# Pool engine's share of the first sample's phase split: ordering against earlier Pool work and the counts its consumers wait for

A Trainium2 kernel in raw Bass, reviewed for correctness before it was run.

## The reference

~~~python
import numpy as np
import jax
import jax.numpy as jnp
def _softmax(x, axis=-1):
    return jax.nn.softmax(x, axis=axis)
def _gelu(x):
    return jax.nn.gelu(x, approximate=True)
def _silu(x):
    return jax.nn.silu(x)
def _sigmoid(x):
    return jax.nn.sigmoid(x)
def _layernorm(x, axis=-1, eps=1e-05):
    m = jnp.mean(x, axis=axis, keepdims=True)
    v = jnp.var(x, axis=axis, keepdims=True)
    return (x - m) / jnp.sqrt(v + eps)
def _scatter_add(tgt, idx, src, axis=0):
    return tgt.at[idx].add(src)
def _segment_sum(src, seg, n):
    return jax.ops.segment_sum(src, seg, n)
kernel_name = 'mk_cond_resid_d2_seqx_r2_8d22db'
def setup_inputs(seed: int=0):
    np.random.seed(seed)
    _w = jnp.asarray
    def _rec_inputs():
        import jax
        import jax.numpy as jnp
        _rk = jax.random.key(seed)
        x = -0.000125 + 0.9999 * jax.random.normal(jax.random.fold_in(_rk, 1), (64, 128, 2048), jnp.float32)
        _lenS = 128 - jax.random.randint(jax.random.fold_in(_rk, 7), (64,), 0, max(1, 128 // 4) + 1, jnp.int32)
        _lenS2 = 128 - jax.random.randint(jax.random.fold_in(_rk, 8), (64,), 0, max(1, 128 // 4) + 1, jnp.int32)
        cond_128 = 0.0061147 + 1.02565 * jax.random.normal(jax.random.fold_in(_rk, 11), (64, 128), jnp.float32)
        fside_S_0 = -0.022604 + 0.987366 * jax.random.normal(jax.random.fold_in(_rk, 12), (128,), jnp.float32)
        return (x, cond_128, fside_S_0)
    x, cond_128, fside_S_0 = _rec_inputs()
    def _L0_cond_setup():
        import jax, jax.numpy as jnp
        import numpy as np
        from jax import lax
        N, C_IN, L = (32, 128, 2048)
        C_OUT, K, GROUPS = (128, 9, 4)
        C_DIM, PAD, STRIDE = (128, 4, 1)
        key = jax.random.key(seed)
        k1, k2, k3, k4, k5 = jax.random.split(key, 5)
        x = jax.random.normal(k1, (N, C_IN, L), dtype=jnp.float32)
        c = jax.random.normal(k2, (N, C_DIM), dtype=jnp.float32)
        weight = jax.random.normal(k3, (C_OUT, C_IN // GROUPS, K), dtype=jnp.float32)
        c_weight = jax.random.normal(k4, (C_OUT, C_DIM), dtype=jnp.float32)
        bias = jax.random.normal(k5, (C_OUT,), dtype=jnp.float32)
        return {'x': x, 'c': c, 'weight': weight, 'c_weight': c_weight, 'bias': bias}
    _L0_cond_all = _L0_cond_setup()
    _L0_cond_in = {k: v for k, v in _L0_cond_all.items() if k in ('weight', 'c_weight')}
    del _L0_cond_all
    def _L1_cond_setup():
        import jax, jax.numpy as jnp
        import numpy as np
        K = 8
        T = 1.0
        D_EMBD = 128
        IN_C = 128
        OUT_C = 128
        BS = 32
        H = 2048
        HID = 128
        key = jax.random.key(seed)
        ks = jax.random.split(key, 10)
        s = lambda fan_in: 1.0 / np.sqrt(fan_in)
        return {'x': jax.random.normal(ks[0], (BS, IN_C, H), dtype=jnp.float32), 'embedding': jax.random.normal(ks[1], (BS, D_EMBD), dtype=jnp.float32), 'W0': jax.random.normal(ks[2], (D_EMBD, HID), dtype=jnp.float32) * s(D_EMBD), 'b0': jnp.zeros((HID,), dtype=jnp.float32), 'W1': jax.random.normal(ks[3], (HID, HID), dtype=jnp.float32) * s(HID), 'b1': jnp.zeros((HID,), dtype=jnp.float32), 'W2': jax.random.normal(ks[4], (HID, K), dtype=jnp.float32) * s(HID), 'b2': jnp.zeros((K,), dtype=jnp.float32), 'weight': jax.random.normal(ks[5], (K, OUT_C, IN_C, 1), dtype=jnp.float32) * s(IN_C), 'bias_k': jax.random.normal(ks[6], (K, OUT_C), dtype=jnp.float32) * 0.1}
    _L1_cond_all = _L1_cond_setup()
    _L1_cond_in = {k: v for k, v in _L1_cond_all.items() if k in ('W0', 'b0', 'W1', 'b1', 'W2', 'b2', 'weight', 'bias_k')}
    del _L1_cond_all
    return {'x': x, 'cond_128': cond_128, 'fside_S_0': fside_S_0, 'L0_cond_weight': _L0_cond_in['weight'], 'L0_cond_c_weight': _L0_cond_in['c_weight'], 'L1_cond_W0': _L1_cond_in['W0'], 'L1_cond_b0': _L1_cond_in['b0'], 'L1_cond_W1': _L1_cond_in['W1'], 'L1_cond_b1': _L1_cond_in['b1'], 'L1_cond_W2': _L1_cond_in['W2'], 'L1_cond_b2': _L1_cond_in['b2'], 'L1_cond_weight': _L1_cond_in['weight'], 'L1_cond_bias_k': _L1_cond_in['bias_k']}
def reference(x, cond_128, fside_S_0, L0_cond_weight, L0_cond_c_weight, L1_cond_W0, L1_cond_b0, L1_cond_W1, L1_cond_b1, L1_cond_W2, L1_cond_b2, L1_cond_weight, L1_cond_bias_k):
    import jax
    import jax.numpy as jnp
    def _L0_cond_ref(x, c, weight, c_weight, bias):
        import jax, jax.numpy as jnp
        import numpy as np
        from jax import lax
        N, C_IN, L = (32, 128, 2048)
        C_OUT, K, GROUPS = (128, 9, 4)
        C_DIM, PAD, STRIDE = (128, 4, 1)
        out = lax.conv_general_dilated(x, weight, window_strides=(STRIDE,), padding=[(PAD, PAD)], dimension_numbers=('NCH', 'OIH', 'NCH'), feature_group_count=GROUPS)
        ctx = jnp.einsum('nd,od->no', c, c_weight)
        out = out + ctx[:, :, None] + bias[None, :, None]
        return out
    def _L1_cond_ref(x, embedding, W0, b0, W1, b1, W2, b2, weight, bias_k):
        import jax, jax.numpy as jnp
        import numpy as np
        K = 8
        T = 1.0
        D_EMBD = 128
        IN_C = 128
        OUT_C = 128
        BS = 32
        H = 2048
        HID = 128
        h = jax.nn.gelu(embedding @ W0 + b0, approximate=False)
        h = jax.nn.gelu(h @ W1 + b1, approximate=False)
        att = jax.nn.softmax((h @ W2 + b2) / T, axis=-1)
        agg_w = jnp.einsum('bk,koi->boi', att, weight[..., 0])
        agg_b = att @ bias_k
        out = jnp.einsum('boi,bih->boh', agg_w, x) + agg_b[:, :, None]
        return out
    x = x + _L0_cond_ref(x, cond_128, L0_cond_weight, L0_cond_c_weight, fside_S_0)
    x = x + _L1_cond_ref(x, cond_128, L1_cond_W0, L1_cond_b0, L1_cond_W1, L1_cond_b1, L1_cond_W2, L1_cond_b2, L1_cond_weight, L1_cond_bias_k)
    return x
_drawn_inputs = setup_inputs
def setup_inputs(seed=0):
    import zlib
    import numpy as np
    out = dict(_drawn_inputs(seed))
    spreads = {'L1_cond_b0': (0.0, 0.627), 'L1_cond_b1': (0.0, 0.436), 'L1_cond_b2': (0.0, 0.348)}
    factors = {'L1_cond_bias_k': 33.446}
    for name, (base, spread) in spreads.items():
        noise = np.random.default_rng([zlib.crc32(name.encode()), seed]).standard_normal(out[name].shape)
        drawn = base * np.exp(spread * noise) if base else spread * noise
        out[name] = jnp.asarray(drawn.astype(out[name].dtype))
    for name, factor in factors.items():
        out[name] = (out[name] * factor).astype(out[name].dtype)
    return out
~~~

## The kernel before

This version failed with a data race:

~~~text
RaceCondition: Serialization hazard (Pool instruction with Q7 core 6 reading SBUF partitions 96-111 then Pool instruction with Q7 core 0 reading SBUF partitions 96-111): the earlier instruction is Pool instruction #7 and engine Pool is only synchronized with Pool instructions through #5 when the current instruction issues; two Q7 cores both reading, or both writing, the same 16 SBUF partitions at the same time can corrupt data and hang the Pool engine (seen on trn2 hardware). Make the Pool engine wait for the earlier instruction's completion before it issues the current one.
Earlier instruction:
I-2396 :  PL TensorScalarAffineSelect out=[dt.float32@ident_set:[[128, 128], [1, 128]]] in=[R[Pool_val_1065353216_2397], dt.float32@ident_set:[[128, 128], [1, 128]]] base=0 pattern=[[-1, 128]] channel_multiplier=1 compare_op=AluOpType.not_equal fill_value=nan  update:S[ident_made]++1
Current instruction:
I-2406 :  PL TensorCopy wait:S[x_loaded0]>=16 out=[dt.float32@x_cv0_set+3072:[[4096, 32], [1, 512]]] in=[dt.float32@x_in0_set+196608:[[2048, 32], [4, 512]]] 
~~~

~~~python
from contextlib import ExitStack
import concourse.bass as bass
from concourse import mybir
F32 = mybir.dt.float32
F32R = mybir.dt.float32r
ALU = mybir.AluOpType
ACT = mybir.ActivationFunctionType
AX = mybir.AxisListType
P = 128
PH = 4
U = 4
Q = 32
DMA = 16
AHEAD = 7
ACT_PHASES = 1
def after(sample, lag):
    n, k = sample
    return n + (k + lag) // U, (k + lag) % U
def number(sample):
    n, k = sample
    return n * U + k
def done(sample, each=1, lag=0):
    n, k = sample
    return n * (U * each) + (k + 1 + lag) * each
def buf(sample):
    return sample[1] % 2
def uses(sample):
    n, k = sample
    return n * (U // 2) + k // 2
def pair_buf(sample):
    return sample[1] // 2
def at_least(eng, sem, value):
    if isinstance(value, int) and value <= 0:
        return
    eng.wait_ge(sem, value)
def cond_resid_kernel(nc, x, cond, bias, conv_w, ctx_w, w0, b0, w1, b1, w2, b2, mix_w, mix_b, out):
    NS, C, T = x.shape
    CG, K = conv_w.shape[1:]
    G = C // CG
    NK = mix_b.shape[0]
    N = T // PH
    PAD = K // 2
    ROUNDS = NS // U
    PC = NK + 2
    assert C == P and CG == Q and G == PH and N == 512 and K <= 2 * PH + 1 and NS % U == 0
    with ExitStack() as stack:
        def sb(name, shape, dt=F32):
            return stack.enter_context(nc.sbuf_tensor(name, shape, dt))
        def sem(name):
            return stack.enter_context(nc.semaphore(name))
        def two(make, name, *args):
            return [make(f"{name}{k}", *args) for k in range(2)]
        x_in = two(sb, "x_in", [P, T])
        x_ph = two(sb, "x_ph", [P, PH, 2, N])
        x_cv = two(sb, "x_cv", [P, G, 2, N])
        x_hi = two(sb, "x_hi", [P, G, N + 2], F32R)
        x_lo = two(sb, "x_lo", [P, G, N + 2], F32R)
        y_st = two(sb, "y_st", [P, N])
        y_in = two(sb, "y_in", [P, PH, N])
        y_hi = sb("y_hi", [P, PH, N], F32R)
        y_lo = sb("y_lo", [P, PH, N], F32R)
        z_out = two(sb, "z_out", [P, T])
        par = two(sb, "par", [P, PC])
        mix_prod = sb("mix_prod", [P, NK, P])
        mix_sum_f = sb("mix_sum_f", [P, P])
        mix_f = sb("mix_f", [P, P])
        mix_hi = two(sb, "mix_hi", [P, P], F32R)
        mix_lo = two(sb, "mix_lo", [P, P], F32R)
        cw_hi = sb("cw_hi", [P, G, 3, P], F32R)
        cw_lo = sb("cw_lo", [P, G, 3, P], F32R)
        cw_f = z_out[0][:, 0:G * 3 * P].rearrange("p (g b o) -> p g b o", g=G, b=3)
        cw_rep = z_out[1][:, 0:K * P].rearrange("o (k q c) -> o k q c", k=K, q=PH)
        cw_nat = z_out[1][:, K * P:K * P + CG * K].rearrange("o (c k) -> o c k", k=K)
        ctxw_nat = sb("ctxw_nat", [P, P])
        cond_nat = sb("cond_nat", [NS, P])
        cond_t = sb("cond_t", [P, NS])
        ctxw_t = sb("ctxw_t", [P, P])
        w0_sb = sb("w0_sb", [P, P])
        w1_sb = sb("w1_sb", [P, P])
        w2_sb = sb("w2_sb", [P, NK])
        b2_sb = sb("b2_sb", [1, NK])
        cols = sb("cols", [P, 3])
        mixb_sb = sb("mixb_sb", [NK, P])
        mixw_nat = y_in[0][:, 0:2, :].rearrange("o q n -> o (q n)").rearrange("o (k i) -> o k i", k=NK)
        mixw_t = sb("mixw_t", [P, NK, P])
        h1 = sb("h1", [P, NS])
        h2 = sb("h2", [P, NS])
        ident = sb("ident", [P, P])
        ones = sb("ones", [NS, P])
        logit = sb("logit", [NS, NK])
        top = sb("top", [NS, 1])
        ntop = sb("ntop", [NS, 1])
        expd = sb("expd", [NS, NK])
        total = sb("total", [NS, 1])
        inv = sb("inv", [NS, 1])
        att = sb("att", [NS, NK])
        mixb_t = sb("mixb_t", [P, NK])
        aggb_prod = mix_prod[:, :, :].rearrange("p k o -> p (k o)")[:, 0:NS * NK].rearrange("p (s k) -> p s k", k=NK)
        att_diag = sb("att_diag", [NS, NS, NK])
        table = sb("table", [P, NS, PC])
        ps = stack.enter_context(nc.psum_tensor("ps", [P, 8, 512], F32))
        y_ps = ps[:, 0:G, :]
        z_ps = ps[:, G:G + PH, :]
        halves = [(slice(0, N // 2), z_ps), (slice(N // 2, N), y_ps)]
        weights_loaded = sem("weights_loaded")
        conv_w_loaded = sem("conv_w_loaded")
        ident_made = sem("ident_made")
        consts_made = sem("consts_made")
        cw_cleared = sem("cw_cleared")
        halos_cleared = sem("halos_cleared")
        taps_spread = sem("taps_spread")
        taps_turned = sem("taps_turned")
        taps_placed_act = sem("taps_placed_act")
        taps_placed_dve = sem("taps_placed_dve")
        conv_w_ready = sem("conv_w_ready")
        cond_turned = sem("cond_turned")
        cond_copied = sem("cond_copied")
        mixw_turned = sem("mixw_turned")
        mixw_copied = sem("mixw_copied")
        mlp_mm = sem("mlp_mm")
        mlp_act = sem("mlp_act")
        soft = sem("soft")
        ctx_mm = sem("ctx_mm")
        att_mm = sem("att_mm")
        table_made = sem("table_made")
        x0_by_dve = sem("x0_by_dve")
        x0_by_pool = sem("x0_by_pool")
        x_loaded = two(sem, "x_loaded")
        x_split_ph = sem("x_split_ph")
        x_moved = two(sem, "x_moved")
        x_hi_made = sem("x_hi_made")
        x_lo_made = sem("x_lo_made")
        y_ready = sem("y_ready")
        y_out_act = sem("y_out_act")
        y_out_dve = sem("y_out_dve")
        y_moved = two(sem, "y_moved")
        y_hi_made = sem("y_hi_made")
        y_lo_made = sem("y_lo_made")
        par_made = sem("par_made")
        prod_made = sem("prod_made")
        mix_sum = sem("mix_sum")
        mix_hi_made = sem("mix_hi_made")
        mix_made = sem("mix_made")
        z_ready = sem("z_ready")
        z_read = sem("z_read")
        z_stored = two(sem, "z_stored")
        def exists(sample):
            n, _ = sample
            return not isinstance(n, int) or 0 <= n < ROUNDS
        def is_last(s):
            return isinstance(s[0], int) and number(s) == NS - 1
        def pipeline(eng, slot):
            last = ROUNDS - (AHEAD + U - 1) // U
            for k in range(U):
                slot((0, k))
            with eng.Fori(1, last) as n:
                for k in range(U):
                    slot((n, k))
            for s in range(U * last, NS + 2):
                slot((s // U, s % U))
        block = stack.enter_context(nc.Block())
        @block.sync
        def _(sp):
            def ahead(*values):
                for v in values:
                    if not isinstance(v, int):
                        sp.compute_val(v)
                return values
            def load(s):
                if not exists(s):
                    return
                b, split = ahead(number(s), done(s, lag=-2))
                at_least(sp, x_split_ph, split)
                sp.dma_start(x_in[buf(s)][:, :], x[b, :, :]).then_inc(x_loaded[buf(s)], DMA)
            def move_x(s, phases, first=0):
                if not exists(s):
                    return
                b = pair_buf(s)
                split, low = ahead(done(s, lag=1), done(s, lag=-3))
                sp.wait_ge(x_split_ph, split)
                at_least(sp, x_lo_made, low)
                for p in phases:
                    for g in range(G):
                        sp.dma_start(x_cv[b][Q * p:Q * p + Q, g, first:2, :],
                                     x_ph[b][Q * g:Q * g + Q, p, first:2, :]).then_inc(x_moved[b], DMA)
            def move_y(s):
                if not exists(s):
                    return
                taken, low = ahead(done(s, G, lag=-1) + 1, done(s, lag=-2))
                sp.wait_ge(y_out_act, taken)
                at_least(sp, y_lo_made, low)
                for r in range(PH):
                    sp.dma_start(y_in[buf(s)][0:Q, r, :],
                                 y_st[buf(s)][Q * r:Q * r + Q, :]).then_inc(y_moved[buf(s)], DMA)
            def store(s):
                if not exists(s):
                    return
                if is_last(s):
                    for h, (cols_h, _) in enumerate(halves):
                        sp.wait_ge(z_read, done(s, lag=-1) + h + 1)
                        t = slice(PH * cols_h.start, PH * cols_h.stop)
                        sp.dma_start(out[number(s), :, t], z_out[buf(s)][:, t]).then_inc(z_stored[buf(s)], DMA)
                    return
                b, read = ahead(number(s), done(s))
                sp.wait_ge(z_read, read)
                sp.dma_start(out[b, :, :], z_out[buf(s)][:, :]).then_inc(z_stored[buf(s)], DMA)
            sp.dma_start(cw_nat[:, :, :], conv_w[:, :, :]).then_inc(conv_w_loaded, DMA)
            load((0, 0))
            load((0, 1))
            for to, of in (
                (cond_nat[:, :], cond[:, :]),
                (ctxw_nat[:, :], ctx_w[:, :]),
                (w0_sb[:, :], w0[:, :]),
                (w1_sb[:, :], w1[:, :]),
                (w2_sb[:, :], w2[:, :]),
                (b2_sb[:, :], b2.rearrange("(a k) -> a k", a=1)),
                (cols[:, 0:1], bias.rearrange("(c a) -> c a", a=1)),
                (cols[:, 1:2], b0.rearrange("(c a) -> c a", a=1)),
                (cols[:, 2:3], b1.rearrange("(c a) -> c a", a=1)),
                (mixb_sb[:, :], mix_b[:, :]),
                (mixw_nat[:, :, :], mix_w.rearrange("k o i a -> o k (i a)")),
            ):
                sp.dma_start(to, of).then_inc(weights_loaded, DMA)
            sp.wait_ge(x0_by_dve, 1)
            sp.wait_ge(x0_by_pool, 1)
            load((0, 2))
            load((0, 3))
            move_x((0, 0), range(PH), first=1)
            for k in range(4, AHEAD):
                load(after((0, 0), k))
            move_x((0, 2), range(0, 2))
            def slot(s):
                store(after(s, -2))
                move_y(s)
                if s[1] % 2:
                    move_x(after(s, 3), range(0, 2))
                else:
                    move_x(after(s, 2), range(2, PH))
                load(after(s, AHEAD))
            pipeline(sp, slot)
            sp.wait_ge(z_stored[0], DMA * (NS // 2))
            sp.wait_ge(z_stored[1], DMA * (NS // 2 + 1))
        @block.tensor
        def _(pe):
            pe.wait_ge(ident_made, 2)
            pe.wait_ge(taps_spread, 1)
            for k in range(K):
                mm = pe.transpose(ps[:, k // 4, k % 4 * P:k % 4 * P + P],
                                  cw_rep[:, k, :, :].rearrange("o q c -> o (q c)"), ident[:, :])
            mm.then_inc(taps_turned, 1)
            pe.wait_ge(weights_loaded, DMA * 11)
            pe.transpose(ps[:, 3, 0:NS], cond_nat[:, :], ident[0:NS, 0:NS])
            pe.transpose(ps[:, 3, 3 * P:3 * P + NK], mixb_sb[:, :], ident[0:NK, 0:NK])
            pe.transpose(ps[:, 3, P:2 * P], ctxw_nat[:, :], ident[:, :]).then_inc(cond_turned, 1)
            for k in range(NK):
                mm = pe.transpose(ps[:, 4 + k // 4, k % 4 * P:k % 4 * P + P], mixw_nat[:, k, :], ident[:, :])
            mm.then_inc(mixw_turned, 1)
            pe.wait_ge(cond_copied, 3)
            pe.matmul(ps[:, 6, 0:NS], w0_sb[:, :], cond_t[:, :], start=True, stop=True).then_inc(mlp_mm, 1)
            pe.matmul(ps[:, 3, 0:NS], ctxw_t[:, :], cond_t[:, :], start=True, stop=True).then_inc(ctx_mm, 1)
            pe.wait_ge(mlp_act, 1)
            pe.matmul(ps[:, 7, 0:NS], w1_sb[:, :], h1[:, :], start=True, stop=True).then_inc(mlp_mm, 1)
            pe.wait_ge(mlp_act, 2)
            pe.wait_ge(consts_made, 1)
            pe.matmul(ps[0:NS, 6, 0:NK], h2[:, :], w2_sb[:, :], start=True, stop=False)
            pe.matmul(ps[0:NS, 6, 0:NK], ones[0:1, 0:NS], b2_sb[:, :], start=False, stop=True).then_inc(mlp_mm, 1)
            def attention():
                pe.wait_ge(soft, 7)
                pe.matmul(ps[:, 7, :], ones[:, :], att_diag[:, :, :].rearrange("p s k -> p (s k)"),
                          start=True, stop=True).then_inc(att_mm, 1)
            def conv(s):
                if not exists(s):
                    return
                pe.wait_ge(x_lo_made, done(s))
                for g in range(G):
                    at_least(pe, y_out_act, done(s, G, lag=-2) + g + 1)
                    if g == G - 1:
                        at_least(pe, y_out_dve, done(s, lag=-1))
                    terms = [(w, xx, b) for w, xx in ((cw_hi, x_hi), (cw_lo, x_hi), (cw_hi, x_lo)) for b in range(3)]
                    for n, (w, xx, b) in enumerate(terms):
                        mm = pe.matmul(y_ps[:, g, :], w[:, g, b, :], xx[buf(s)][:, g, b:b + N],
                                       start=n == 0, stop=n == len(terms) - 1)
                    mm.then_inc(y_ready, 1)
            def mix(s):
                if not exists(s):
                    return
                if is_last(s):
                    mix_last(s)
                    return
                pe.wait_ge(y_lo_made, done(s))
                pe.wait_ge(mix_made, done(s))
                at_least(pe, z_read, done(s, lag=-1))
                for r in range(PH):
                    terms = [(mix_hi, y_hi), (mix_lo, y_hi), (mix_hi, y_lo)]
                    for n, (w, yy) in enumerate(terms):
                        mm = pe.matmul(z_ps[:, r, :], w[buf(s)][:, :], yy[:, r, :],
                                       start=n == 0, stop=n == len(terms) - 1)
                mm.then_inc(z_ready, 1)
            def mix_last(s):
                pe.wait_ge(mix_made, done(s))
                for h, (cols_h, banks) in enumerate(halves):
                    pe.wait_ge(y_lo_made, done(s, lag=-1) + h + 1)
                    if h == 0:
                        pe.wait_ge(z_read, done(s, lag=-1))
                    else:
                        pe.wait_ge(y_out_act, done(s, G))
                        pe.wait_ge(y_out_dve, done(s))
                    for r in range(PH):
                        terms = [(mix_hi, y_hi), (mix_lo, y_hi), (mix_hi, y_lo)]
                        for n, (w, yy) in enumerate(terms):
                            mm = pe.matmul(banks[:, r, 0:N // 2], w[buf(s)][:, :], yy[:, r, cols_h],
                                           start=n == 0, stop=n == len(terms) - 1)
                    mm.then_inc(z_ready, 1)
            def slot(s):
                conv(s)
                if isinstance(s[0], int) and number(s) == 0:
                    attention()
                mix(after(s, -1))
            pe.wait_ge(conv_w_ready, 2)
            pe.wait_ge(halos_cleared, 4)
            pe.wait_ge(table_made, 1)
            pipeline(pe, slot)
        def place(k, q):
            r = (q - k) % PH
            return r, (k - PAD + r - q) // PH + 1
        def put_taps(eng, phases, write, placed):
            eng.wait_ge(taps_turned, 1)
            eng.wait_ge(cw_cleared, 1)
            for q in phases:
                for k in range(K):
                    r, b = place(k, q)
                    n = write(cw_f[Q * q:Q * q + Q, :, b, Q * r:Q * r + Q],
                              ps[Q * q:Q * q + Q, k // 4, k % 4 * P:k % 4 * P + P].rearrange("c (g o) -> c g o", g=G))
            n.then_inc(placed, 1)
        def move_x0(eng, groups, copy, moved):
            eng.wait_ge(x_loaded[0], DMA)
            for g in groups:
                for p in range(PH):
                    n = copy(x_cv[0][Q * p:Q * p + Q, g, 0, :],
                             x_in[0][Q * g:Q * g + Q, :].rearrange("c (n q) -> c q n", q=PH)[:, p, :])
            n.then_inc(moved, 1)
        @block.scalar
        def _(act):
            def split_phases(s):
                if not exists(s):
                    return
                act.wait_ge(x_loaded[buf(s)], DMA * (uses(s) + 1))
                at_least(act, x_moved[pair_buf(s)], DMA * PH * G * s[0])
                nc.scalar.activation(x_ph[pair_buf(s)][:, :, buf(s), :], x_in[buf(s)][:, :].rearrange("c (n q) -> c q n", q=PH),
                                     ACT.Copy).then_inc(x_split_ph, 1)
            def take_y(s, g):
                if not exists(s):
                    return
                act.wait_ge(y_ready, done(s, G, lag=-1) + g + 1)
                if g == 0:
                    at_least(act, y_moved[buf(s)], DMA * PH * uses(s))
                    nc.scalar.activation(y_st[buf(s)][:, :], y_ps[:, 0, :], ACT.Copy).then_inc(y_out_act, 1)
                    return
                if g == 1:
                    at_least(act, y_lo_made, done(s, lag=-2))
                for r in range(ACT_PHASES if g == G - 1 else PH):
                    n = nc.scalar.activation(y_in[buf(s)][Q * g:Q * g + Q, r, :], y_ps[Q * r:Q * r + Q, g, :], ACT.Copy)
                n.then_inc(y_out_act, 1)
            def take_z(s):
                if not exists(s):
                    return
                if is_last(s):
                    act.wait_ge(par_made, done(s))
                    act.wait_ge(z_stored[buf(s)], DMA * uses(s))
                    for h, (cols_h, banks) in enumerate(halves):
                        act.wait_ge(z_ready, done(s, lag=-1) + h + 1)
                        nc.scalar.activation(
                            z_out[buf(s)][:, :].rearrange("c (n q) -> c q n", q=PH)[:, :, cols_h],
                            banks[:, :, 0:N // 2], ACT.Identity,
                            bias=par[buf(s)][:, NK + 1:NK + 2]).then_inc(z_read, 1)
                    return
                act.wait_ge(z_ready, done(s))
                act.wait_ge(par_made, done(s))
                at_least(act, z_stored[buf(s)], DMA * uses(s))
                nc.scalar.activation(z_out[buf(s)][:, :].rearrange("c (n q) -> c q n", q=PH), z_ps[:, :, :],
                                     ACT.Identity, bias=par[buf(s)][:, NK + 1:NK + 2]).then_inc(z_read, 1)
            def copy(o, i):
                return nc.scalar.activation(o, i, ACT.Copy)
            move_x0(act, (0, 1), copy, x_split_ph)
            put_taps(act, (2, 3), copy, taps_placed_act)
            split_phases((0, 1))
            split_phases((0, 2))
            act.wait_ge(weights_loaded, DMA * 11)
            act.wait_ge(mlp_mm, 1)
            nc.scalar.activation(h1[:, :], ps[:, 6, 0:NS], ACT.Gelu, bias=cols[:, 1:2]).then_inc(mlp_act, 1)
            act.wait_ge(mlp_mm, 2)
            nc.scalar.activation(h2[:, :], ps[:, 7, 0:NS], ACT.Gelu, bias=cols[:, 2:3]).then_inc(mlp_act, 1)
            split_phases((0, 3))
            act.wait_ge(soft, 3)
            nc.scalar.activation(expd[:, :], logit[:, :], ACT.Exp, bias=ntop[:, 0:1]).then_inc(mlp_act, 1)
            split_phases((1, 0))
            def slot(s):
                take_z(after(s, -2))
                take_y(s, 0)
                split_phases(after(s, AHEAD - 2))
                for g in range(1, G):
                    take_y(s, g)
            pipeline(act, slot)
        @block.vector
        def _(dve):
            def split_x(s):
                if not exists(s):
                    return
                if isinstance(s[0], int) and number(s) == 0:
                    dve.wait_ge(x_split_ph, 1)
                    dve.wait_ge(x0_by_dve, 1)
                    dve.wait_ge(x0_by_pool, 1)
                else:
                    dve.wait_ge(x_moved[pair_buf(s)], DMA * PH * G * (s[0] + 1))
                at_least(dve, y_ready, done(s, G, lag=-2))
                nc.vector.tensor_copy(x_hi[buf(s)][:, :, 1:N + 1], x_cv[pair_buf(s)][:, :, buf(s), :]).then_inc(x_hi_made, 1)
                dve.wait_ge(x_hi_made, done(s))
                nc.vector.tensor_tensor(x_lo[buf(s)][:, :, 1:N + 1], x_cv[pair_buf(s)][:, :, buf(s), :],
                                        x_hi[buf(s)][:, :, 1:N + 1].bitcast(F32), ALU.subtract).then_inc(x_lo_made, 1)
            def take_y(s):
                if not exists(s):
                    return
                dve.wait_ge(y_ready, done(s, G))
                g = G - 1
                for r in range(ACT_PHASES, PH):
                    n = nc.vector.tensor_copy(y_in[buf(s)][Q * g:Q * g + Q, r, :], y_ps[Q * r:Q * r + Q, g, :])
                n.then_inc(y_out_dve, 1)
            def split_y(s):
                if not exists(s):
                    return
                dve.wait_ge(y_out_act, done(s, G))
                dve.wait_ge(y_out_dve, done(s))
                dve.wait_ge(y_moved[buf(s)], DMA * PH * (uses(s) + 1))
                dve.wait_ge(par_made, done(s))
                at_least(dve, z_ready, done(s, lag=-1))
                y_bias = par[buf(s)][:, NK:NK + 1]
                for h, (c, _) in enumerate(halves if is_last(s) else [(slice(0, N), None)]):
                    nc.vector.tensor_scalar(y_hi[:, :, c], y_in[buf(s)][:, :, c], y_bias, None,
                                            ALU.add).then_inc(y_hi_made, 1)
                    dve.wait_ge(y_hi_made, done(s) + h)
                    nc.vector.scalar_tensor_tensor(out=y_lo[:, :, c], in0=y_in[buf(s)][:, :, c], scalar=y_bias,
                                                   in1=y_hi[:, :, c].bitcast(F32), op0=ALU.add,
                                                   op1=ALU.subtract).then_inc(y_lo_made, 1)
            dve.wait_ge(conv_w_loaded, DMA)
            nc.vector.tensor_copy(cw_rep[:, :, :, :],
                                  cw_nat[:, :, :].rearrange("o c k -> o k c").unsqueeze(2)
                                  .broadcast_to([P, K, PH, CG])).then_inc(taps_spread, 1)
            move_x0(dve, (2,), nc.vector.tensor_copy, x0_by_dve)
            put_taps(dve, (0, 1), nc.vector.tensor_copy, taps_placed_dve)
            dve.wait_ge(cond_turned, 1)
            nc.vector.tensor_copy(cond_t[:, :], ps[:, 3, 0:NS]).then_inc(cond_copied, 1)
            nc.vector.tensor_copy(ctxw_t[:, :], ps[:, 3, P:2 * P]).then_inc(cond_copied, 1)
            nc.vector.tensor_copy(mixb_t[:, :], ps[:, 3, 3 * P:3 * P + NK]).then_inc(cond_copied, 1)
            dve.wait_ge(taps_placed_act, 1)
            dve.wait_ge(taps_placed_dve, 1)
            dve.wait_ge(ident_made, 2)
            nc.vector.tensor_tensor(cw_f[:, :, 1, :], cw_f[:, :, 1, :],
                                    ident[:, :].unsqueeze(1).broadcast_to([P, G, P]),
                                    ALU.add).then_inc(taps_placed_dve, 1)
            dve.wait_ge(taps_placed_dve, 2)
            nc.vector.tensor_copy(cw_hi[:, :, :, :], cw_f[:, :, :, :]).then_inc(conv_w_ready, 1)
            dve.wait_ge(conv_w_ready, 1)
            nc.vector.tensor_tensor(cw_lo[:, :, :, :], cw_f[:, :, :, :], cw_hi[:, :, :, :].bitcast(F32),
                                    ALU.subtract).then_inc(conv_w_ready, 1)
            dve.wait_ge(ctx_mm, 1)
            nc.vector.tensor_scalar(table[:, :, NK:NK + 1].rearrange("p s a -> p (s a)"), ps[:, 3, 0:NS],
                                    cols[:, 0:1], None, ALU.add).then_inc(table_made, 1)
            dve.wait_ge(mlp_mm, 3)
            nc.vector.tensor_copy(logit[:, :], ps[0:NS, 6, 0:NK]).then_inc(soft, 1)
            dve.wait_ge(soft, 1)
            nc.vector.tensor_reduce(top[:, :], logit[:, :], AX.X, ALU.max).then_inc(soft, 1)
            dve.wait_ge(soft, 2)
            nc.vector.tensor_scalar(ntop[:, :], top[:, :], -1.0, None, ALU.mult).then_inc(soft, 1)
            split_x((0, 0))
            dve.wait_ge(mlp_act, 3)
            nc.vector.tensor_reduce(total[:, :], expd[:, :], AX.X, ALU.add).then_inc(soft, 1)
            dve.wait_ge(soft, 4)
            nc.vector.reciprocal(inv[:, :], total[:, :]).then_inc(soft, 1)
            dve.wait_ge(soft, 5)
            nc.vector.tensor_scalar(att[:, :], expd[:, :], inv[:, 0:1], None, ALU.mult).then_inc(soft, 1)
            dve.wait_ge(soft, 6)
            nc.vector.tensor_tensor(att_diag[:, :, :], ident[0:NS, 0:NS].unsqueeze(2).broadcast_to([NS, NS, NK]),
                                    att[:, :].unsqueeze(1).broadcast_to([NS, NS, NK]), ALU.mult).then_inc(soft, 1)
            dve.wait_ge(mixw_turned, 1)
            nc.vector.tensor_copy(mixw_t[:, :, :].rearrange("i k o -> i (k o)"),
                                  ps[:, 4:6, :].rearrange("i b n -> i (b n)")).then_inc(mixw_copied, 1)
            def finish_table():
                dve.wait_ge(att_mm, 1)
                nc.vector.tensor_copy(table[:, :, 0:NK], ps[:, 7, :].rearrange("p (s k) -> p s k", k=NK)
                                      ).then_inc(table_made, 1)
                dve.wait_ge(table_made, 2)
                nc.vector.tensor_tensor(aggb_prod, table[:, :, 0:NK],
                                        mixb_t[:, :].unsqueeze(1).broadcast_to([P, NS, NK]),
                                        ALU.mult).then_inc(table_made, 1)
                dve.wait_ge(table_made, 3)
                nc.vector.tensor_reduce(table[:, :, NK + 1:NK + 2].rearrange("p s a -> p (s a)"), aggb_prod,
                                        AX.X, ALU.add).then_inc(table_made, 1)
            def slot(s):
                split_y(after(s, -1))
                split_x(after(s, 1))
                if isinstance(s[0], int) and number(s) == 0:
                    finish_table()
                take_y(s)
            pipeline(dve, slot)
        @block.gpsimd
        def _(pool):
            nc.gpsimd.memset(ident[:, :], 0.0).then_inc(ident_made, 1)
            pool.wait_ge(ident_made, 1)
            nc.gpsimd.affine_select(out=ident[:, :], in_=ident[:, :], compare_op=ALU.not_equal, fill=1.0,
                                    base=0, pattern=[[-1, P]], channel_multiplier=1).then_inc(ident_made, 1)
            nc.gpsimd.memset(cw_f[:, :, :, :], 0.0).then_inc(cw_cleared, 1)
            for part in (x_hi, x_lo):
                for k in range(2):
                    nc.gpsimd.memset(part[k][:, :, 0:N + 2:N + 1].bitcast(F32), 0.0).then_inc(halos_cleared, 1)
            nc.gpsimd.memset(ones[:, :], 1.0).then_inc(consts_made, 1)
            move_x0(pool, (3,), nc.gpsimd.tensor_copy, x0_by_pool)
            def mix_matrix(s):
                if not exists(s):
                    return
                at_least(pool, z_read, done(s, lag=-2))
                pool.wait_ge(table_made, 4)
                nc.gpsimd.tensor_copy(par[buf(s)][:, :], table[:, number(s), :]).then_inc(par_made, 1)
                pool.wait_ge(par_made, done(s))
                nc.gpsimd.tensor_tensor(mix_prod[:, :, :], mixw_t[:, :, :],
                                        par[buf(s)][:, 0:NK].unsqueeze(2).broadcast_to([P, NK, P]),
                                        ALU.mult).then_inc(prod_made, 1)
                pool.wait_ge(prod_made, done(s))
                for n, half in enumerate((4, 2)):
                    nc.gpsimd.tensor_tensor(mix_prod[:, 0:half, :], mix_prod[:, 0:half, :],
                                            mix_prod[:, half:2 * half, :], ALU.add).then_inc(mix_sum, 1)
                    pool.wait_ge(mix_sum, done(s, 3, lag=-1) + n + 1)
                nc.gpsimd.tensor_tensor(mix_sum_f[:, :], mix_prod[:, 0, :], mix_prod[:, 1, :],
                                        ALU.add).then_inc(mix_sum, 1)
                pool.wait_ge(mix_sum, done(s, 3))
                nc.gpsimd.tensor_tensor(mix_f[:, :], mix_sum_f[:, :], ident[:, :], ALU.add)
                nc.gpsimd.tensor_tensor(mix_hi[buf(s)][:, :], mix_sum_f[:, :], ident[:, :],
                                        ALU.add).then_inc(mix_hi_made, 1)
                pool.wait_ge(mix_hi_made, done(s))
                nc.gpsimd.tensor_tensor(mix_lo[buf(s)][:, :], mix_f[:, :], mix_hi[buf(s)][:, :].bitcast(F32),
                                        ALU.subtract).then_inc(mix_made, 1)
                pool.wait_ge(mix_made, done(s))
            pool.wait_ge(table_made, 4)
            pool.wait_ge(mixw_copied, 1)
            pipeline(pool, mix_matrix)
_INS = ["x", "cond_128", "fside_S_0", "L0_cond_weight", "L0_cond_c_weight", "L1_cond_W0", "L1_cond_b0",
        "L1_cond_W1", "L1_cond_b1", "L1_cond_W2", "L1_cond_b2", "L1_cond_weight", "L1_cond_bias_k"]
def kernel(**inputs):
    import numpy as np
    import concourse.bacc as bacc
    from concourse.bass_utils import run_bass_kernel_spmd
    nc = bacc.Bacc("TRN2", target_bir_lowering=False, num_devices=1)
    arrays, args = {}, []
    for name in _INS:
        a = np.ascontiguousarray(inputs[name])
        arrays[f"in_{name}_dram"] = a
        args.append(nc.dram_tensor(f"in_{name}_dram", a.shape, mybir.dt.from_np(a.dtype), kind="ExternalInput").ap())
    shape = inputs["x"].shape
    args.append(nc.dram_tensor("out_dram", shape, F32, kind="ExternalOutput").ap())
    cond_resid_kernel(nc, *args)
    r = run_bass_kernel_spmd(nc, [arrays], core_ids=[0])
    return r.results[0]["out_dram"]
~~~

## The change

The first sample's phase split is done on chip by three engines: the Scalar engine takes channel groups 0 and 1, the Vector engine group 2 and the Pool engine group 3. The Pool copies read partitions 96-127 and write partitions 32p to 32p+31, so their Q7 cores touch partitions that other cores used in earlier Pool instructions. The change makes Pool wait for all its earlier memsets and the `affine_select`, then issues the four phase copies one at a time, each waiting for the one before. `x0_by_pool` now counts four copies, so the sync queue and the Vector engine wait for `PH`.

~~~diff
--- before.py
+++ after.py
@@ -221,9 +221,9 @@
                 (mixw_nat[:, :, :], mix_w.rearrange("k o i a -> o k (i a)")),
             ):
                 sp.dma_start(to, of).then_inc(weights_loaded, DMA)
             sp.wait_ge(x0_by_dve, 1)
-            sp.wait_ge(x0_by_pool, 1)
+            sp.wait_ge(x0_by_pool, PH)
             load((0, 2))
             load((0, 3))
             move_x((0, 0), range(PH), first=1)
             for k in range(4, AHEAD):
@@ -408,9 +408,9 @@
                     return
                 if isinstance(s[0], int) and number(s) == 0:
                     dve.wait_ge(x_split_ph, 1)
                     dve.wait_ge(x0_by_dve, 1)
-                    dve.wait_ge(x0_by_pool, 1)
+                    dve.wait_ge(x0_by_pool, PH)
                 else:
                     dve.wait_ge(x_moved[pair_buf(s)], DMA * PH * G * (s[0] + 1))
                 at_least(dve, y_ready, done(s, G, lag=-2))
                 nc.vector.tensor_copy(x_hi[buf(s)][:, :, 1:N + 1], x_cv[pair_buf(s)][:, :, buf(s), :]).then_inc(x_hi_made, 1)
@@ -512,9 +512,20 @@
             for part in (x_hi, x_lo):
                 for k in range(2):
                     nc.gpsimd.memset(part[k][:, :, 0:N + 2:N + 1].bitcast(F32), 0.0).then_inc(halos_cleared, 1)
             nc.gpsimd.memset(ones[:, :], 1.0).then_inc(consts_made, 1)
-            move_x0(pool, (3,), nc.gpsimd.tensor_copy, x0_by_pool)
+            pool.wait_ge(ident_made, 2)
+            pool.wait_ge(cw_cleared, 1)
+            pool.wait_ge(halos_cleared, 4)
+            pool.wait_ge(consts_made, 1)
+            pool.wait_ge(x_loaded[0], DMA)
+            g = G - 1
+            for p in range(PH):
+                nc.gpsimd.tensor_copy(
+                    x_cv[0][Q * p:Q * p + Q, g, 0, :],
+                    x_in[0][Q * g:Q * g + Q, :].rearrange("c (n q) -> c q n", q=PH)[:, p, :]
+                ).then_inc(x0_by_pool, 1)
+                pool.wait_ge(x0_by_pool, p + 1)
             def mix_matrix(s):
                 if not exists(s):
                     return
                 at_least(pool, z_read, done(s, lag=-2))
~~~

## The check

The check is the build for the chip, then a run in the instruction-level simulator with its race detector on. The run must end, and the outputs must be finite and agree with the reference within bounds. The ways it can end:

A. it passes
B. a data race: two accesses to the same memory (SBUF, PSUM or DRAM) that nothing orders, a PSUM bank conflict among them
C. a semaphore race: a wait that different increments can meet, or an increment or clear that is not ordered with a wait and can change what the wait sees
D. deadlock or hang: instructions wait on each other for ever, whether the build finds the cycle, the simulator stops, or the run times out
E. NaN or inf turns up in an output or on the way
F. wrong values: finite, but they differ from the reference by more than the check allows
G. a read of memory that was never written or still holds another tile's data, or an access out of bounds
H. the build refuses the kernel: no space, an operand or instruction that the hardware rules do not allow, or a check of the builder such as low-precision accumulation
I. the chip stops the program with an error

## The review, before the run

**Pool against its own earlier work (highest risk).** The reported hazard was core 6 reading partitions 96-111 for `affine_select` while core 0 read them for the first copy. Pool issues eight instructions before the copies.
- Two increment `ident_made`, one `cw_cleared`, four `halos_cleared` and one `consts_made`.
- The new waits are 2, 1, 4 and 1, so every earlier instruction is covered by its own count.

**Between the copies.** All four read `x_in[0][96:128]` and write partitions 32p to 32p+31. Each increments `x0_by_pool`, and `pool.wait_ge(x0_by_pool, p + 1)` follows it. The wait after p=3 also covers the first `mix_matrix` instruction. From there every Pool operand starts at partition 0 over all 128 partitions, so each core stays on its own slice. The unsignalled `mix_f` write is followed on the same cores by `mix_hi`, whose completion is awaited before `mix_lo`.

**Counts.** `x0_by_pool` ends at 4 and only Pool raises it. Its outside waiters are `sp` before `load((0, 2))` and `split_x((0, 0))`; both now ask for `PH` = 4. No wait for 1 is left outside Pool's own chain. `x0_by_dve` still gets one increment, on the last of four in-order Vector copies.

**Reuse of `x_in[0]`.** `load((0, 2))` overwrites it after `x0_by_dve` 1, `x0_by_pool` 4 and `x_split_ph` ≥ 1, which is the Scalar engine's `move_x0`. All three readers have finished. They have also passed `x_loaded[0]` ≥ 16 before the next increment of that semaphore.

**`x_cv[0]`.** The on-chip copies fill slot 0; `move_x((0, 0), range(PH), first=1)` fills only slot 1. Slot 0 of `x_ph[0]` is unwritten then and is not read. The pair's 16 DMAs give 256, which matches `DMA * PH * G * (s[0] + 1)`. Refilling for (1,0) waits for `x_lo_made` ≥ 2. The inlined copy has the same index map as `move_x0`.

**Deadlock.** Pool's new waits depend on its own memsets and on the first x load, which `sp` queues second. `sp` then needs Vector's group 2 copy, which needs only the conv weights and that load. `load((1, 1))` needs `x_split_ph` 4, after the two Gelus; the weight DMAs those need are already queued. `load((1, 2))` needs `split_phases((1, 0))`, which needs `soft` 3 and `x_moved[0]` 256; neither depends on a later `sp` instruction. In the steady state, slot s loads sample s+7 after the split of s+5, whose load was issued at slot s-2.

**PSUM.** Taps use banks 0-2: Scalar reads partitions 64-127 and Vector 0-63, which are different quadrants. Bank 3 is rewritten only after `cond_copied` 3, and conv starts after `table_made` 1. Banks 4-7 are drained before `mix_made` 1 lets the first mix write. For g=3, Scalar reads quadrant 0 and Vector quadrants 1-3.

**Aliases.** `cw_f`, `cw_rep` and `cw_nat` are dead once `conv_w_ready` is 2. `take_z` follows that through `z_ready`. `mixw_nat` in `y_in[0]` is read by transposes that precede conv in PE order.

**Tail.** The loop covers rounds 1-13 and the tail samples 56-65, with out-of-range ones dropped by `exists`. The last sample adds a second store on `z_stored[1]`, giving 32 + 1 = 33 as awaited.

**Numerics and reads.** For tap k and input phase q, `place` gives r=(q-k)%4 and block b in 0..2, distinct for each tap. The identity goes to b=1. Halo columns 0 and 513 are cleared, and PE waits for `halos_cleared` 4. The hi/lo split keeps three of four products. The tensor list is unchanged, at roughly 200,000 bytes per partition, within the usable SBUF the Trainium skill's SBUF page gives.

**Least trusted place.** The Pool copies across partition blocks deserve the least trust, because the earlier run stopped at the first and nothing after it has been exercised. The waits around them close each hazard found.

Chances: A 86%, B 5%, C 2%, D 2%, E 1%, F 2%, G 1%, H 1%, I 0%.

Forecast: A

## The result

The version passed the check.

## Why

The only fault shown by a run was in Pool's own order, and the change closes it. In the earlier run, the `affine_select` on `ident` had core 6 reading partitions 96-111. The first phase copy had core 0 reading the same partitions, from `x_in0_set+196608`. Pool had waited only for `ident_made` 1 and for the x load, so nothing held the copy behind the `affine_select`. Two reads are enough for this hazard, so the absence of a data dependency did not help.

**Earlier Pool work.** Pool issues eight instructions before the copies. Two raise `ident_made`, one `cw_cleared`, four `halos_cleared` and one `consts_made`. The new waits ask for 2, 1, 4 and 1, so all eight are complete. Only a count of 2 on `ident_made` covers the `affine_select` by its own semaphore, since that instruction makes the second increment. The tool counts Pool instructions "through #5", so the waits on later memsets might cover it as well; that was not run.

**Copy against copy.** All four copies read `x_in[0]` partitions 96-127 and write a different block of 32 partitions each. `pool.wait_ge(x0_by_pool, p + 1)` follows each copy, so at most one is in flight. This needs an increment on every copy. The old helper signalled only on the last and gave Pool nothing to wait on between them.

**Consumers of the count.** With four increments, a consumer that still asked for 1 could run after the first copy. `sp` could then issue `load((0, 2))` into `x_in[0]` while copies p=1 to 3 still had to read it. `split_x((0, 0))` could read group 3 of `x_cv[0]` before partitions 32-127 were written. Both waits now read `x0_by_pool, PH`, and `PH` is 4, the loop's count. No other code outside Pool waits on this semaphore.

**Into the steady state.** The wait after p=3 orders the copies before `mix_matrix`. There is a second ordering: `pool.wait_ge(table_made, 4)` depends on `finish_table`. That runs on the Vector engine after `split_x((0, 0))`, which has itself waited for all four copies. From there Pool's operands start at partition 0 and cover 128 partitions, so a core meets only its own slice. This, together with the fact that the two only read `mix_sum_f` and `ident` and write different tensors, is what lets `mix_f` and `mix_hi` be issued with no wait between them. The unsignalled `mix_f` is read by `mix_lo`, which comes after the wait on `mix_hi_made`, an increment made by a later instruction on the same cores.

**No cycle.** The copies need Pool's own memsets and `affine_select` and the first x load, which `sp` queues before it waits on `x0_by_pool`. The added waits therefore ask nothing of an instruction behind them.

The two runs differ only in this ordering and these counts, and the second passed. That decides that the change as a whole suffices.

It does not decide which waits were needed. The tool named only the first pair. The three waits on memsets that only write, the waits between copies, and the last wait, which `table_made` seems to make redundant, were never left out one at a time (not run). How Pool assigns cores to a copy whose input and output start in different blocks is shown only for the first copy. The rest of the kernel is unchanged, and its passing rests on the run and the counts above.

## On a chip

No chip run is shown. The Trainium skill's GPSIMD page reports stale reads measured on trn2 when one Q7 core reads what another wrote in the preceding Pool instruction. The code now waits at the places where its cores cross, but the accuracy of the chip's own `Gelu` and `Exp` tables and the real timing are left open.

## The review in hindsight

The forecast of A was right. The deciding step was to list Pool's eight earlier instructions by semaphore and match them against the new waits: "The new waits are 2, 1, 4 and 1, so every earlier instruction is covered by its own count." The second was to look for every waiter on the semaphore whose meaning had changed, and to find that both outside consumers "now ask for `PH` = 4".

The review also followed Pool past the copies into `mix_matrix`, where the unsignalled `mix_f` is followed on the same cores by `mix_hi`, whose completion is awaited before `mix_lo` reads it.

One phrase is a little wide. "The waits around them close each hazard found" covers one hazard that a run reported and others that were only reasoned out. The review does not separate the wait on the `affine_select`, which answers the tool message, from those on memsets, whose need no run shows. It also does not mention that `table_made` already orders the copies before `mix_matrix`. Neither point affects the forecast.

## What to carry to other kernels

On Pool, program order does not order one Q7 core against another, and the detector objects even when two cores only read the same 16 partitions. When a Pool instruction's input or output does not start at partition 0, list every earlier Pool instruction still in flight and check that a wait covers it, and check the Pool instructions that follow it in the same way. When a semaphore changes from one increment for a batch to one per instruction, find every waiter and check its threshold against the increments it now needs; a waiter on the whole batch needs the new total.
